# A change to a kernel

A Trainium2 kernel in Tile. Each change is traced through the code before it is run; then its result is given, and at the end why.

## The inputs

From the reference program:

~~~python
kernel_name = 'mk_xattn_ffn_d1_seqx_r2_db2d44'
~~~

The reference program's inputs, by name, type and shape:

~~~text
x: float32 [32, 512, 512]
ctx_1024: float32 [32, 512, 512]
L0_xattn_Wq: float32 [512, 512]
L0_xattn_bq: float32 [512]
L0_xattn_Wk: float32 [512, 512]
L0_xattn_bk: float32 [512]
L0_xattn_Wv: float32 [512, 512]
L0_xattn_bv: float32 [512]
L0_ffn_gate_weight: float32 [8, 512]
L0_ffn_ln_gamma: float32 [512]
L0_ffn_ln_beta: float32 [512]
L0_ffn_wi: float32 [8, 512, 2048]
L0_ffn_wo: float32 [8, 2048, 512]
L0_ffn_conf_w1: float32 [256, 512]
L0_ffn_conf_b1: float32 [256]
L0_ffn_conf_w2: float32 [1, 256]
L0_ffn_conf_b2: float32 [1]
L0_ffn_comp_w: float32 [1, 512]
L0_ffn_comp_b: float32 [1]
~~~

## The kernel

This version passes the check below. Parts that the changes do not touch are left out, as marked.

~~~python
import heapq
from contextlib import ExitStack
import numpy as np
import concourse.bass as bass
import concourse.tile as tile
from concourse import mybir
from concourse._compat import with_exitstack
from concourse.masks import make_identity
F32 = mybir.dt.float32
I32 = mybir.dt.int32
AF = mybir.ActivationFunctionType
ALU = mybir.AluOpType
AX = mybir.AxisListType
P = 128
B, S, D = 32, 512, 512
E, I = 8, 2048
CAP = 1024
TC = S // P
DC = D // P
IC = I // P
EPS = 1e-5
FILTER0 = float(np.exp(4.5j * np.arctan(np.log(1e-10))).real)
UNFILLED = float(1 << 20)
def _constants():
# ... lines 25 to 54 left out
    def parts(even, odd):
        even = even[0:P].reshape(P, 2, 2, P // 2).transpose(0, 2, 1, 3).reshape(P, 1, 2 * P)
        return np.concatenate([even, odd.reshape(2, P, 2 * P).transpose(1, 0, 2)], axis=1)
# ... lines 58 to 67 left out
    return {"fwd": f(fwd), "fwdq": f(fwdq), "inv": f(inv), "wave": f(wave)}, float(gain)
def _bc(ap, shape):
    return ap.to_broadcast(shape)
@with_exitstack
def tile_xattn_ffn(ctx: ExitStack, tc: tile.TileContext, a: dict, gain: float):
# ... lines 73 to 75 left out
    const = ctx.enter_context(tc.tile_pool(name="const", bufs=1))
    dram = ctx.enter_context(tc.tile_pool(name="dram", bufs=1, space=bass.MemoryType.DRAM))
    tokbuf = dram.tile([n_tok, D], F32, name="tokbuf")
    meta = [dram.tile([n_slot, 2], I32, name=f"meta{t}") for t in range(TC)]
    ident = const.tile([P, P], F32, name="ident")
    make_identity(nc, ident)
    gamma = const.tile([P, DC], F32, name="gamma")
    nc.sync.dma_start(gamma, a["gamma"])
    beta = const.tile([P, DC], F32, name="beta")
    nc.sync.dma_start(beta, a["beta"])
    marks = attention_and_routing(tc, a, gain, ident, gamma, beta, tokbuf, meta)
    experts(tc, a, ident, gamma, beta, tokbuf, meta, marks)
class Timeline:
    def __init__(self):
        self.heap, self.count = [], 0
    def at(self, t, f, *args):
        heapq.heappush(self.heap, (t, self.count, f, args))
        self.count += 1
    def steps(self, t, dt, gen):
        def step():
            for _ in gen:
                yield dt
        self.at(t, step)
    def run(self):
        while self.heap:
            t, _, f, args = heapq.heappop(self.heap)
            more = f if hasattr(f, "__next__") else f(*args)
            if f is not next and hasattr(more, "__next__"):
                wait = next(more, None)
                if wait is not None:
                    self.at(t + wait, more)
def in_order(tc, first):
    last = {}
    for ins in list(tc.nc.cur_bb.bb.instructions)[first:]:
        prev = last.get(ins.engine)
        if prev is not None:
            tc.add_manual_dep(
                ins, prev,
                mybir.DependencyInfo(mybir.DependencyClass.NoSync, mybir.DependencyReason.DATA),
                reason="planned order",
            )
        last[ins.engine] = ins.name
def rsqrt(nc, pool, x, n, name, most, tag):
    y = pool.tile([P, n], F32, tag=f"rs_y{tag}", bufs=1 + (tag == "n"), name=f"rs_{name}", padded_shape=[P, most])
    bits = pool.tile([P, n], I32, tag=f"rs_i{tag}", bufs=1 + (tag == "n"), name=f"rsi_{name}", padded_shape=[P, most])
    nc.vector.tensor_scalar(bits, x.bitcast(I32), 1, None, ALU.logical_shift_right)
    yield y
    nc.vector.tensor_scalar(y.bitcast(I32), bits, -1.0, float(0x5F3759DF), ALU.mult, ALU.add)
    yield y
    t = pool.tile([P, n], F32, tag=f"rs_t{tag}", bufs=1 + (tag == "n"), name=f"rst_{name}", padded_shape=[P, most])
    for _ in range(3):
        nc.vector.tensor_tensor(t, y, y, ALU.mult)
        yield y
        nc.vector.scalar_tensor_tensor(t, t, -0.5, x, ALU.mult, ALU.mult)
        yield y
        nc.vector.scalar_tensor_tensor(y, t, 1.5, y, ALU.add, ALU.mult)
        yield y
def exp(nc, pool, x, n, name, most):
    tile1 = lambda tag, dt: pool.tile([P, n], dt, tag=tag, name=f"{tag}_{name}", padded_shape=[P, most], bufs=1)
    ki, k, r, e, two = (
        tile1(t, d) for t, d in (("ex_i", I32), ("ex_k", F32), ("ex_r", F32), ("ex_e", F32), ("ex_2", I32))
    )
# ... lines 138 to 156 left out
def attention_and_routing(tc, a, gain, ident, gamma, beta, tokbuf, meta):
    nc = tc.nc
    x_in, ctx_in = a["x"], a["ctx"]
    H = TC // 2
    HS = S // 2
    L = P + 1
    Q = P // DC
    first = len(nc.cur_bb.bb.instructions)
    plan = Timeline()
    at, steps = plan.at, plan.steps
    ROW = 61.0
    base = [0.0] + [53.1 + ROW * b for b in range(B + 2)]
    end = base[B]
    marks = {}
    with ExitStack() as es:
        pool = lambda name, bufs, **kw: es.enter_context(tc.tile_pool(name=name, bufs=bufs, **kw))
# ... lines 173 to 179 left out
        prodp = pool("prodp", 1)
# ... lines 181 to 183 left out
        tokp = pool("tokp", 1)
        xzp = pool("xzp", 2)
        nyp = pool("nyp", 2)
        sm = pool("sm", 2)
# ... lines 188 to 192 left out
        tt = nc.vector.tensor_tensor
        tok_rows = lambda ap: ap.rearrange("(t p) d -> p t d", p=P)
        rows = lambda ap: ap.rearrange("(c p) n -> p c n", p=P)
        w = [{} for _ in range(B)]
        nmean, vsum, fac, off = (wp.tile([P, B, TC], F32, name=n) for n in ("nmean", "vsum", "fac", "off"))
        wave = wp.tile([P, TC], F32, name="wave")
        fwd = fwdp.tile([P, 1 + H, 2 * P], F32, name="fwd")
        fwdq = fwdp.tile([P, 1 + H, 2 * P], F32, name="fwdq")
        inv = wp.tile([P, 2, P + HS], F32, name="inv")
        wt = {n: wtp.tile([P, DC, D], F32, name=f"w{n}") for n in "kvq"}
        bias = dr.tile([3, 4, HS], F32, name="bias", bufs=1)
        plain = {}
        gate = wp.tile([P, DC, Q], F32, name="gate")
        four = wp.tile([P, E], F32, name="four")
        ones = wp.tile([P, P], F32, name="ones")
        tri = wp.tile([P, P], F32, name="tri")
        iota8 = wp.tile([P, TC, E], F32, name="iota8")
        iota8m = wp.tile([P, TC, E], F32, name="iota8m")
        itok = wp.tile([P, TC], F32, name="itok")
        empty = wp.tile([P, E * CAP // P, 2], I32, name="empty")
        before = [None] * (B + 1)
        def load_weight(n):
            p, tag = {"k": (resp, "r"), "v": (resp, "r"), "q": (tokp, "tok")}[n]
            plain[n] = p.tile([P, DC, D], F32, tag=tag, name=f"w{n}_plain")
            nc.sync.dma_start(plain[n], rows(a[f"w{n}"]))
        def turn_weight(n, h, copy):
            copy(
                wt[n][:, :, h * HS : (h + 1) * HS].rearrange("p c (f j) -> p c f j", j=2),
                plain[n].rearrange("p c (j h f) -> p c h f j", j=2, h=2)[:, :, h],
            )
        def offsets():
            plain = prodp.tile([1, 3, D], F32, tag="pb", name="bias_plain")
# ... lines 225 to 227 left out
            t = prodp.tile([1, 3, 4, HS], F32, tag="pa", name="bias_blocks")
# ... lines 229 to 237 left out
        def small_tables():
# ... lines 239 to 253 left out
            before[0] = sm.tile([P, TC + 1, E], F32, tag="before", name="before_0", bufs=2)
            nc.vector.memset(before[0][:, 0, :], 0.0)
        def load_stats(b):
            p, tag = (tokp, "tokT") if b == 1 else (xsp, "xs")
            w[b]["xs"] = p.tile([P, TC, D], F32, tag=tag, name=f"xs_{b}")
            nc.sync.dma_start(w[b]["xs"], tok_rows(x_in[b]))
        def stats(b, t0, t1):
            def sums(t):
                if t == 0:
                    w[b]["total"] = sm.tile([P, TC], F32, tag="total", name=f"total_{b}")
                x = w[b]["xs"][:, t, :]
                nc.scalar.activation(x, x, AF.Identity, accum_out=w[b]["total"][:, t : t + 1])
            def squares(t):
                x = w[b]["xs"][:, t, :]
                nc.scalar.activation(
                    x, x, AF.Square, bias=nmean[:, b, t : t + 1], accum_out=vsum[:, b, t : t + 1]
                )
# ... lines 271 to 274 left out
        def first_stats(t):
            if "mx" not in w[0]:
                w[0]["mx"] = sm.tile([P, TC, 2], F32, tag="mv", name="mx")
            mv = w[0]["mx"]
            st = sm.tile([P, 6], F32, tag="bnst", name=f"bx_{t}")
            nc.vector.bn_stats(st, w[0]["xs"][:, t, :])
            nc.vector.bn_aggr(mv[:, t, :], st)
            if t == TC - 1:
                nc.vector.tensor_scalar(nmean[:, 0, :], mv[:, :, 0], -1.0, None, ALU.mult)
                nc.vector.tensor_scalar(vsum[:, 0, :], mv[:, :, 1], float(D), None, ALU.mult)
        def factors(b0, b1):
            n = (b1 - b0) * TC
            most = 10 * TC
            flat = lambda ap: ap[:, b0:b1, :].rearrange("p b t -> p (b t)")
            tile1 = lambda tag: sm.tile([P, n], F32, tag=tag, name=f"{tag}_{b0}", padded_shape=[P, most], bufs=1)
            v, nm = flat(vsum), flat(nmean)
            arg = sm.tile([P, 2 * n], F32, tag="fa", name=f"fa_{b0}", padded_shape=[P, 2 * most], bufs=1)
            nc.vector.tensor_scalar(arg[:, 0:n], v, 1.0 / D, EPS, ALU.mult, ALU.add)
            yield
            nc.vector.tensor_scalar(arg[:, n:], v, 1e-30, None, ALU.add)
            yield
            for r in rsqrt(nc, sm, arg, 2 * n, f"f{b0}", 2 * most, "f"):
                yield
            rs, zr = r[:, 0:n], r[:, n : 2 * n]
            s0 = tile1("s")
            nc.vector.scalar_tensor_tensor(s0, v, -1.0, zr, ALU.mult, ALU.mult)
            yield
            tt(s0, s0, rs, ALU.mult)
            yield
            for s in exp(nc, sm, s0, n, f"{b0}", most):
                yield
            nc.vector.tensor_scalar(s, s, 1.0, None, ALU.add)
            yield
            nc.vector.reciprocal(s, s)
            yield
            u = tile1("u")
            for _ in range(10):
                nc.vector.tensor_scalar(u, s, -1.0, 1.0, ALU.mult, ALU.add)
                yield
                nc.vector.scalar_tensor_tensor(s, s, 3.9, u, ALU.mult, ALU.mult)
                yield
            nc.vector.tensor_scalar(s, s, -0.5, 0.1, ALU.add, ALU.mult)
            yield
            nc.vector.scalar_tensor_tensor(s, s, 1.0, rs, ALU.add, ALU.mult)
            yield
            shape = [P, b1 - b0, TC]
            tt(fac[:, b0:b1, :], s.rearrange("p (b t) -> p b t", t=TC), _bc(wave.unsqueeze(1), shape), ALU.mult)
            yield
            nc.gpsimd.tensor_tensor(flat(off), flat(fac), nm, ALU.mult)
            yield
        def load(b, n, src):
            w[b][n] = inp.tile([P, TC, D], F32, tag=n, name=f"{n}_{b}")
            nc.sync.dma_start(w[b][n], tok_rows(src[b]))
        def fold(b, n, tag, i, eng=nc.gpsimd):
            if i == 0:
                w[b][tag] = foldp.tile([P, 2, H, D], F32, tag=tag, name=f"{tag}_{b}")
            src, to = w[b][n], w[b][tag]
            out, l, r, op = (
                (to[:, 1], src[:, 0:H, :], src[:, H:TC, :], ALU.subtract),
                (src[:, 0:H, :], src[:, 0:H, :], src[:, H:TC, :], ALU.add),
                (to[:, 0, 0, :], src[:, 0, :], src[:, 1, :], ALU.add),
                (to[:, 0, 1, :], src[:, 0, :], src[:, 1, :], ALU.subtract),
            )[i]
            eng.tensor_tensor(out, l, r, op)
        def scale(b, t):
            x = w[b]["x"][:, t, :]
            nc.scalar.activation(
                x, x, AF.Identity, bias=off[:, b, t : t + 1], scale=fac[:, b, t : t + 1]
            )
        def forward(b, src, table, tag, t):
            def mm(dc):
                if dc == 0:
                    w[b][tag] = fp.tile([P, DC, S], F32, tag=tag, name=f"{tag}_{b}")
                w[b]["ps", tag, dc] = ps = ps_f.tile([P, S], F32, tag="psf", name=f"ps_{tag}_{b}_{dc}")
                even = ps[:, 0:HS].rearrange("p (r q f) -> p q r f", r=2, q=2)
                for i in range(H):
                    nc.tensor.matmul(
                        ps[:, HS:], w[b][src][:, 1, i, dc * P : (dc + 1) * P], table[:, 1 + i, :],
                        start=(i == 0), stop=(i == H - 1),
                    )
                for q in range(2):
                    nc.tensor.matmul(
                        even[:, q], w[b][src][:, 0, q, dc * P : (dc + 1) * P],
                        table[:, 0, q * P : (q + 1) * P].rearrange("p (r f) -> p r f", r=2),
                        start=True, stop=True,
                    )
            for dc in range(DC):
                at(t + 1.31 * dc, mm, dc)
                at(t + 1.31 * (dc + 1) + 0.05, lambda dc=dc: nc.scalar.copy(w[b][tag][:, dc, :], w[b]["ps", tag, dc]))
        def project(b, n, c, t0, t1, t_blk):
# ... lines 365 to 368 left out
            def mm(ri):
                if ri == 0:
                    w[b][key] = ps_p.tile([P, 2, D], F32, tag="psp", name=f"pp_{n}_{b}_{c}")
                for dc in range(DC):
                    lo = (c * 2 + ri) * P
                    nc.tensor.matmul(
                        w[b][key][:, ri, :], w[b][f][:, dc, lo : lo + P], wt[n][:, dc, :],
                        start=(dc == 0), stop=(dc == DC - 1),
                    )
            def nyquist():
                if "ny" not in w[b]:
                    w[b]["ny"] = nyp.tile([1, 3, D], F32, tag="ny", name=f"ny_{b}", bufs=1)
                nc.scalar.copy(w[b]["ny"][:, i, :], w[b][key][0:1, 1, :])
            def no_imaginary():
                row = w[b][key][0:1, 1, :]
                nc.scalar.activation(row, row, AF.Copy, scale=0.0)
            def halves():
                w[b]["xz", n, c] = xzp.tile([P, 2, HS], F32, tag="xz", name=f"xz_{n}_{b}_{c}")
                nc.scalar.copy(w[b]["xz", n, c][:, ::-1, :], w[b][key][:, :, HS:])
            def block(part, op):
                if ("blk", c) not in w[b]:
                    w[b]["blk", c] = blkp.tile(
                        [P, 3, 4, 2 * (P if c else L)], F32, tag=f"blk{c}", name=f"blk{c}_{b}"
                    )
                tt(blk()[:, part, 0 : 2 * P], w[b][key][:, :, 0:HS], w[b]["xz", n, c], op)
# ... lines 394 to 402 left out
        def nyquist_lanes(b, lo, hi, t, t_blk):
            n = hi - lo
            def out():
                w[b]["nyid", lo] = dr.tile([n, D], F32, tag=f"nyid{n}", name=f"nyid_{b}_{lo}")
                nc.sync.dma_start(
                    w[b]["nyid", lo].rearrange("n d -> (n d)").unsqueeze(0),
                    w[b]["ny"][:, lo:hi, :].rearrange("o n d -> o (n d)"),
                )
            def back():
                w[b]["nyi", lo] = nyp.tile([P, n, 2, 2], F32, tag="nyi", name=f"nyi_{b}_{lo}", padded_shape=[P, 3, 2, 2])
                with nc.allow_non_contiguous_dma(reason="one row"):
                    nc.sync.dma_start(
                        w[b]["nyi", lo], w[b]["nyid", lo].rearrange("n (h f j) -> f n h j", h=2, j=2)
                    )
            def offset():
                nc.gpsimd.dma_start(
                    w[b]["blk", 0][0:1, lo:hi, :, 0 : 2 * P], bias[lo:hi].unsqueeze(0), accum_op=ALU.add
                )
            def spread():
                lane = w[b]["nyi", lo]
                b5 = w[b]["blk", 0][:, lo:hi].rearrange("p n (r q) x -> p n r q x", r=2)[:, :, :, :, 2 * P :]
                nc.gpsimd.tensor_copy(b5[:, :, :, 0, :], lane)
                nc.gpsimd.tensor_copy(b5[:, :, 0, 1, :], lane[:, :, 0, :])
                nc.gpsimd.tensor_scalar(b5[:, :, 1, 1, :], lane[:, :, 1, :], -1.0, None, ALU.mult)
# ... lines 427 to 430 left out
        def matrix_product(b, c, second):
# ... lines 432 to 437 left out
            ab = [
                prodp.tile([P, 16 * L], F32, tag=tag, name=f"{tag}_{name}")[:, 0 : 16 * n].rearrange(
# ... lines 440 to 466 left out
            o = blkp.tile([P, 8 * L], F32, tag="prod", name=f"o_{name}", bufs=2)
# ... lines 468 to 474 left out
        def components(b, c):
            if c == 0:
                w[b]["y"] = yp.tile([P, 2, 2, D], F32, tag="y", name=f"y_{b}")
            o5 = w[b]["o", c].rearrange("p (r q) (f j) -> p r q j f", r=2, j=2)
            if c == 0:
                lane = w[b]["nyo"] = nyp.tile([P, 2, 2], F32, tag="nyo", name=f"nyo_{b}")
# ... lines 481 to 490 left out
        def nyquist_row(b, t):
            def out():
                w[b]["nyod"] = dr.tile([P, 4], F32, tag="nyod", name=f"nyod_{b}")
                nc.sync.dma_start(w[b]["nyod"], w[b]["nyo"].rearrange("p j h -> p (j h)"))
            def back():
                with nc.allow_non_contiguous_dma(reason="one row"):
                    marks["row"] = nc.sync.dma_start(
                        w[b]["y"][0:1, 0, 1, :].rearrange("o (g f) -> o g f", f=P),
                        w[b]["nyod"].rearrange("f (o g) -> o g f", o=1),
                    )
            at(t, out)
            at(t + 2.1, back)
        def inverse_even(b):
            for q in range(2):
                w[b]["ps", q] = ps_f.tile([P, D], F32, tag="psf", name=f"even_{b}_{q}")
            for ri in range(2):
                for q in range(2):
                    k = slice(q * P // 2, (q + 1) * P // 2)
                    nc.tensor.matmul(
                        w[b]["ps", q], inv[k, ri, 0:P], w[b]["y"][k, 0, ri, :], start=(ri == 0), stop=(ri == 1)
                    )
        def second(b):
            w[b]["r"] = resp.tile([P, TC, D], F32, tag="r", name=f"r_{b}")
            nc.scalar.copy(w[b]["r"][:, 1, :], w[b]["ps", 1])
        def even(b, t):
            r = w[b]["r"]
            tt(r[:, t, :], w[b]["ps", 0], r[:, 1, :], (ALU.add, ALU.subtract)[t])
        def inverse_odd(b, t):
            w[b]["ps", t] = ps = ps_f.tile([P, D], F32, tag="psf", name=f"odd_{b}_{t}")
            for ri in range(2):
                nc.tensor.matmul(
                    ps, inv[:, ri, (1 + t) * P : (2 + t) * P], w[b]["y"][:, 1, ri, :], start=(ri == 0), stop=(ri == 1)
                )
        def odd(b, t, h, last=False):
            r = w[b]["r"]
            part = r[:, (h if last else 0) * H + t, :]
            tt(r[:, h * H + t, :], part, w[b]["ps", t], (ALU.add, ALU.subtract)[h])
        def add_input(b):
            nc.gpsimd.dma_start(w[b]["r"], tok_rows(x_in[b]), accum_op=ALU.add)
        def residual(b, t_even, t_odd, t_input):
            at(t_even, inverse_even, b)
            at(t_even + 1.85, second, b)
            at(t_even + 2.55, even, b, 0)
            at(t_even + 3.15, even, b, 1)
            for t in range(H):
                at(t_odd + 1.75 * t, inverse_odd, b, t)
                at(t_odd + 1.75 * (t + 1) + 0.1, odd, b, t, 1)
                at(t_odd + 1.75 * (t + 1) + 0.7, odd, b, t, 0)
            at(t_input, add_input, b)
        def residual_last(b, t_even, t_odd):
            def copy(t):
                r = w[b]["r"]
                nc.scalar.copy(r[:, H + t, :], r[:, t, :])
            at(t_even, inverse_even, b)
            at(t_even + 1.85, second, b)
            for t in range(H):
                at(t_even + 2.55 + 0.6 * t, even, b, t)
                at(t_even + 3.2 + 0.7 * t, copy, t)
                at(t_odd + 1.75 * t, inverse_odd, b, t)
                s = t_odd + 1.75 * (t + 1) + 0.1
                at(s, odd, b, t, 0, True)
                at(s + 0.6, odd, b, t, 1, True)
                at(s + 1.2, bn, b, t)
                at(s + 1.9, bn, b, H + t)
            at(t_even + 4.7, add_input, b)
        def bn(b, t):
            if "mv" not in w[b]:
                w[b]["mv"] = sm.tile([P, TC, 2], F32, tag="mv", name=f"mv_{b}")
            st = sm.tile([P, 6], F32, tag="bnst", name=f"bn_{b}_{t}")
            nc.vector.bn_stats(st, w[b]["r"][:, t, :])
            nc.vector.bn_aggr(w[b]["mv"][:, t, :], st)
        def norms(b):
            mv = w[b]["mv"]
            arg = sm.tile([P, 2, TC], F32, tag="na", name=f"na_{b}")
            nc.vector.tensor_scalar(arg[:, 0, :], mv[:, :, 1], EPS, None, ALU.add)
            yield
            nc.vector.scalar_tensor_tensor(arg[:, 1, :], arg[:, 0, :], EPS, mv[:, :, 1], ALU.mult, ALU.add)
            yield
            for r in rsqrt(nc, sm, arg.rearrange("p a t -> p (a t)"), 2 * TC, f"n{b}", 2 * TC, "n"):
                yield
            r = r.rearrange("p (a t) -> p a t", a=2)
            w[b]["rs"] = r[:, 1, :]
            w[b]["nm"] = nm = sm.tile([P, 2, TC], F32, tag="nb", name=f"nb_{b}")
            marks["norms"] = nc.vector.scalar_tensor_tensor(
                nm, r, -1.0, _bc(mv[:, :, 0].unsqueeze(1), [P, 2, TC]), ALU.mult, ALU.mult
            )
            yield
            w[b]["one"] = one = sm.tile([P, TC], F32, tag="n1", name=f"n1_{b}")
            nc.gpsimd.tensor_scalar(one, r[:, 0, :], 1.0, None, ALU.add)
            yield
        def token(b, t):
            if t == 0:
                w[b]["tok"] = tokp.tile([P, TC, D], F32, tag="tok", name=f"tok_{b}")
            nc.scalar.activation(
                w[b]["tok"][:, t, :], w[b]["r"][:, t, :], AF.Identity,
                bias=w[b]["nm"][:, 1, t : t + 1], scale=w[b]["rs"][:, t : t + 1],
            )
        def result(b, t):
            r = w[b]["r"][:, t, :]
            nc.scalar.activation(
                r, r, AF.Identity, bias=w[b]["nm"][:, 0, t : t + 1], scale=w[b]["one"][:, t : t + 1]
            )
        def store(b, to, n):
            marks[n, b] = nc.sync.dma_start(tok_rows(to[b * S : (b + 1) * S, :]), w[b][n])
        def transposes(b, dc, ts, psum=None):
            if "tokT" not in w[b]:
                w[b]["tokT"] = tokp.tile([P, DC, S], F32, tag="tokT", name=f"tokT_{b}")
            if ("pt", dc) not in w[b]:
                w[b]["pt", dc] = psum() if psum else ps_t.tile([P, S], F32, tag="pst", name=f"pt_{b}_{dc}")
            for t in ts:
                nc.tensor.transpose(
                    w[b]["pt", dc][:, t * P : (t + 1) * P], w[b]["tok"][:, t, dc * P : (dc + 1) * P], ident
                )
        def turned(b, dc, vector=False):
            to, ps = w[b]["tokT"][:, dc, :], w[b]["pt", dc]
            g, o = gamma[:, dc : dc + 1], beta[:, dc : dc + 1]
            if vector:
                nc.vector.tensor_scalar(to, ps, g, o, ALU.mult, ALU.add)
            else:
                nc.scalar.activation(to, ps, AF.Identity, bias=o, scale=g)
        def logits(b):
            w[b]["lp"] = ps_t.tile([P, S], F32, tag="pst", name=f"lp_{b}")
            for dc in range(DC):
                nc.tensor.matmul(
                    w[b]["lp"][dc * Q : (dc + 1) * Q, :], gate[:, dc, :], w[b]["tokT"][:, dc, :],
                    start=True, stop=True,
                )
        def shares(b):
            w[b]["lps"] = w[b]["tokT"][:, 0, :]
            nc.scalar.copy(w[b]["lps"], w[b]["lp"])
        def add_shares(b):
            w[b]["lg"] = ps_s.tile([P, TC, E], F32, tag="pss", name=f"lg_{b}")
            for t in range(TC):
                nc.tensor.matmul(
                    w[b]["lg"][:, t, :], w[b]["lps"][:, t * P : (t + 1) * P], four, start=True, stop=True
                )
        def choose(b):
            shape = [P, TC, E]
            tile8 = lambda n: sm.tile(shape, F32, tag=n, name=f"{n}_{b}")
            tile1 = lambda n: sm.tile([P, TC], F32, tag=n, name=f"{n}_{b}")
            bc = lambda ap: _bc(ap.unsqueeze(2), shape)
            lg = w[b]["lg"]
            mx = tile1("mx")
            nc.vector.tensor_reduce(mx, lg, AX.X, ALU.max)
            yield
            d = tile8("d")
            tt(d, lg, bc(mx), ALU.subtract)
            ex = tile8("ex")
            nc.scalar.activation(ex, d, AF.Exp)
            d8 = tile8("d8")
            yield
            nc.vector.tensor_scalar(d8, d, 0.0, float(-E), ALU.is_ge, ALU.mult)
            yield
            tt(d8, d8, iota8, ALU.add)
            yield
            w[b]["top"] = top = tile1("top")
            nc.vector.tensor_reduce(top, d8, AX.X, ALU.min)
            yield
            w[b]["hot"] = hot = tile8("hot")
            tt(hot, iota8m, bc(top), ALU.is_equal)
            yield
            for t in range(TC):
                tt(before[b][:, t + 1, :], before[b][:, t, :], hot[:, t, :], ALU.add)
                yield
            w[b]["row"] = row = sm.tile([P, TC, 2], I32, tag="row", name=f"row_{b}")
            nc.vector.tensor_scalar(row[:, :, 0], itok, float(b * S), None, ALU.add)
            yield
            den = tile1("den")
            nc.vector.tensor_reduce(den, ex, AX.X, ALU.add)
            yield
            nc.vector.reciprocal(row.bitcast(F32)[:, :, 1], den)
            yield
            nc.vector.tensor_scalar(top, top, float(E), float(CAP), ALU.add, ALU.mult)
            yield
        def ranks(b):
            w[b]["rk"] = rk = ps_s.tile([P, TC, E], F32, tag="pss", name=f"rk_{b}")
            flat = lambda ap: ap.rearrange("p t e -> p (t e)")
            nc.tensor.matmul(flat(rk), tri, flat(w[b]["hot"]), start=True, stop=False)
            nc.tensor.matmul(flat(rk), ones, flat(before[b][:, 0:TC, :]), start=False, stop=True)
        def place(b):
            hot, top = w[b]["hot"], w[b]["top"]
            tt(hot, w[b]["rk"], hot, ALU.mult)
            yield
            rank = sm.tile([P, TC], F32, tag="rank", name=f"rank_{b}")
            nc.vector.tensor_reduce(rank, hot, AX.X, ALU.add)
            yield
            tt(top, top, rank, ALU.add)
            yield
            nc.vector.tensor_scalar(rank, rank, float(CAP), UNFILLED, ALU.is_ge, ALU.mult)
            yield
            w[b]["slot"] = slot = sm.tile([P, TC], I32, tag="slot", name=f"slot_{b}")
            marks["slot"] = tt(slot, top, rank, ALU.add)
            yield
        def count(b):
            if b + 1 < B:
                before[b + 1] = sm.tile([P, TC + 1, E], F32, tag="before", name=f"before_{b + 1}", bufs=2)
                nc.vector.tensor_copy(before[b + 1][:, 0, :], before[b][:, TC, :])
        def scatter(b):
            for t in range(TC):
                nc.gpsimd.indirect_dma_start(
                    out=meta[t],
                    out_offset=bass.IndirectOffsetOnAxis(ap=w[b]["slot"][:, t : t + 1], axis=0),
                    in_=w[b]["row"][:, t, :],
                    in_offset=None,
                    bounds_check=E * CAP - 1,
                    oob_is_err=False,
                )
        pair = {}
        def two(dc):
            if dc % 2 == 0:
                pair[dc // 2] = ps_p.tile([P, 2, S], F32, tag="psp", name=f"pt_pair_{dc // 2}")
            return pair[dc // 2][:, dc % 2, :]
# ... lines 703 to 731 left out
        for b in range(2, B):
            ahead += [(b, 19.4, 36.6)] + [(b, 47.0, 55.0)] * (b < 11)
        for b, (row, t0, t1) in zip(range(2, B), ahead):
            stats(b, base[row] + t0, base[row] + t1)
            if b + 1 < B:
                at(base[row] + t1 + 3.0, load_stats, b + 1)
        steps(14.5, 0.21, factors(0, 2))
        steps(51.2, 0.5, factors(2, 4))
        for b0, b1 in ((4, 7), (7, 13), (13, 23), (23, B)):
            two_rows = b0 > 7
            chain = factors(b0, b1)
            for r in range(b0 - 2 - two_rows, b0 - 1):
                for i in range(30 if two_rows else 60):
                    at(base[r] + 36.0 + (1.1 if two_rows else 0.55) * i, next, chain, None)
        for b in range(B):
            o = base[b]
            last = b == B - 1
            if b == 0:
                for i in range(4):
                    at((-3.6, -2.5, -1.4, -0.8)[i], fold, 0, "ctx", "cs", i, nc.vector)
                    at((29.6, 30.7, 31.8, 32.4)[i], fold, 0, "x", "qs", i, nc.vector)
                for t in range(TC):
                    at(26.6 + 0.74 * t, scale, 0, t)
            if b + 1 < B:
                tx, tc_, tq, tq2 = {0: (40.2, 35.0, 43.5, 45.7), 1: (35.2, 29.0, 38.3, 43.9)}.get(
                    b, (10.7, 11.0, 19.5, 31.0)
                )
                for t in range(TC):
                    at(o + tx + 0.74 * t, scale, b + 1, t)
                for i in range(4):
                    at(o + tc_ + (0.0, 2.8, 5.6, 7.0)[i], fold, b + 1, "ctx", "cs", i)
                    at(
                        o + (tq, tq + 2.8, tq2, tq2 + 1.4)[i] - (0.0, 1.7, 0.0, 0.8)[i] * (b == 0),
                        fold, b + 1, "x", "qs", i, (nc.gpsimd, nc.vector)[b == 0],
                    )
                if b + 2 < B:
                    at(o + tc_ + 8.5, load, b + 2, "ctx", ctx_in)
                    at(o + tq2 + 2.9, load, b + 2, "x", x_in)
            forward(b, "cs", fwd, "cf", o)
            if b == 0:
                times = {"k0": (5.9, 9.35, 14.6), "v0": (12.8, 16.25, 21.5), "k1": (19.7, 23.15, 27.4)}
                times |= {"v1": (26.6, 30.05, 34.3), "q0": (39.3, 42.75, 48.0), "q1": (46.2, 49.65, 53.9)}
                forward(0, "qs", fwdq, "qf", 33.5)
            else:
                times = {"k0": (10.5, 13.95, 19.2), "q0": (17.4, 21.8, 27.0), "v0": (25.65, 29.55, 34.8)}
                times |= {"k1": (36.2, 43.9, 47.6), "q1": (47.3, 50.65, 54.8), "v1": (54.15, 57.6, 68.2)}
                if last:
                    times |= {"v1": (54.15, 59.4, 64.4)}
                forward(b, "qs", fwdq, "qf", o + 5.25)
# ... lines 781 to 793 left out
            nyquist_row(b, o + pt[2] + 0.7)
            steps(o + pt[3], 1.05, matrix_product(b, 1, False))
            steps(o + pt[4], 1.05, matrix_product(b, 1, True))
            steps(o + pt[5], 0.6, components(b, 1))
            o1, o2 = base[b + 1], base[b + 2]
            if not last:
                residual(b, o1 + 33.5, o1 + 40.4, o1 + 46.0)
            if b < B - 2:
                for t in range(TC):
                    at(o1 + 59.8 + 0.7 * t, bn, b, t)
                    at(o2 + 13.7 + 0.74 * t, token, b, t)
                    at(o2 + 50.4 + 0.74 * t, result, b, t)
                steps(o2 + 2.3, 0.5, norms(b))
                at(o2 + 16.8, store, b, tokbuf, "tok")
                at(o2 + 53.5, store, b, a["out"], "r")
                for dc, (t0, t1) in enumerate(((21.3, 21.8), (25.2, 26.9), (29.1, 29.6), (33.0, 33.9))):
                    at(o2 + t0, transposes, b, dc, range(TC))
                    at(o2 + t1, turned, b, dc)
                at(o2 + 35.2, logits, b)
                at(o2 + 36.3, shares, b)
                at(o2 + 39.65, add_shares, b)
                steps(o2 + 44.5, 0.4, choose(b))
                at(o2 + 51.5, count, b)
                at(o2 + 54.1, ranks, b)
                steps(o2 + 55.2, 0.35, place(b))
                at(o2 + 57.2, scatter, b)
            elif b == B - 2:
                for t in range(TC):
                    at(end + 14.9 + 0.7 * t, bn, b, t)
                    at(end + 20.8 + 0.72 * t, token, b, t)
                    at(end + 35.0 + 0.72 * t, result, b, t)
                steps(end + 17.7, 0.18, norms(b))
                at(end + 23.7, store, b, tokbuf, "tok")
                at(end + 38.0, store, b, a["out"], "r")
                for dc in range(DC):
                    other = lambda dc=dc: ps_p.tile([P, 2, S], F32, tag="psp", name=f"pt_{B - 2}_{dc}")[:, 0, :]
                    at(end + 23.7 + 0.9 * dc, transposes, b, dc, range(TC), other if dc % 2 else None)
                    at(end + 24.3 + 0.9 * dc, turned, b, dc)
                at(end + 27.6, logits, b)
                at(end + 28.0, shares, b)
                at(end + 28.6, add_shares, b)
                steps(end + 29.2, 0.17, choose(b))
                at(end + 31.2, ranks, b)
                at(end + 32.2, count, b)
                steps(end + 32.3, 0.2, place(b))
                at(end + 33.4, scatter, b)
            else:
                residual_last(b, o + 57.6, end + 15.0)
                steps(end + 21.6, 0.25, norms(b))
                for t in range(TC):
                    at(end + 25.5 + 0.72 * t, token, b, t)
                    at(end + 38.5 + 0.72 * t, result, b, t)
                    for dc in range(DC):
                        at(end + 28.8 + 0.72 * t, transposes, b, dc, (t,), lambda dc=dc: two(dc))
                at(end + 28.4, store, b, tokbuf, "tok")
                at(end + 41.4, store, b, a["out"], "r")
                for dc in range(DC):
                    at(end + 31.8 + 0.7 * (dc // 2), turned, b, dc, dc % 2 == 1)
                at(end + 33.3, logits, b)
                at(end + 34.4, shares, b)
                at(end + 35.1, add_shares, b)
                steps(end + 35.5, 0.22, choose(b))
                at(end + 37.9, ranks, b)
                steps(end + 38.9, 0.22, place(b))
                at(end + 40.1, scatter, b)
        plan.run()
        in_order(tc, first)
        return marks
P1, P2, P3, P4, P5, P6, P7 = (0, 0), (1, 2), (6, 3), (3, 6), (4, 4), (5, 5), (2, 1)
def sums_a(nc, s):
    tt = nc.vector.tensor_tensor
    tt(s(4), s(2), s(3), ALU.add)
    tt(s(5), s(4), s(0), ALU.subtract)
    tt(s(6), s(1), s(5), ALU.subtract)
    return tt(s(2), s(0), s(2), ALU.subtract)
def sums_b(nc, s):
    tt = nc.vector.tensor_tensor
    tt(s(4), s(1), s(0), ALU.subtract)
    tt(s(5), s(3), s(4), ALU.subtract)
    tt(s(6), s(2), s(5), ALU.subtract)
    tt(s(1), s(3), s(1), ALU.subtract)
def block_product(nc, psum, temp, name, lhs, rhs, k, out=(None,) * 4, then=(None,) * 4):
    tt = nc.vector.tensor_tensor
    def product(n, which):
        to = psum.tile([P, 2, 256], F32, tag="r", name=f"r{n}_{name}")
        a, b = which
        for m in range(2):
            for i in range(k):
                nc.tensor.matmul(to[:, m, :], lhs(a, m, i), rhs(b, i), start=(i == 0), stop=(i == k - 1))
        return to
    tile = lambda tag, **kw: temp.tile([P, 2, 256], F32, tag=tag, name=f"{tag}_{name}", **kw)
    c = list(out)
    def result(i, place, x, y):
        c[i] = place if c[i] is None else c[i]
        tt(c[i], x, y, ALU.add)
        if then[i] is not None:
            then[i]()
# ... lines 891 to 902 left out
def experts(tc, a, ident, gamma, beta, tokbuf, meta, marks):
    nc = tc.nc
    after = lambda i: tc.issue_after(getattr(i, "ins", i))
    n_tok = B * S
    SC = CAP // P
    H = min(512, CAP)
    HC = H // P
    G = 4
    N = 256
    with ExitStack() as es:
        pool = lambda name, bufs, **kw: es.enter_context(tc.tile_pool(name=name, bufs=bufs, **kw))
        wip = pool("wip", 1)
# ... lines 915 to 922 left out
        def load_wi(e, g):
            t = wip.tile([P, 7, 2, N], F32, tag=f"wi{g}", name=f"wi_{e}_{g}")
            for h in range(2):
                cut = a["wi"][e][:, (h * G + g) * N : (h * G + g + 1) * N]
                nc.sync.dma_start(
                    t[:, 2 * h : 2 * h + 2].rearrange("p s k i -> p (s k) i"),
                    cut.rearrange("(c p) i -> p c i", p=P),
                )
            return t
        def sum_wi(t):
            sums_a(nc, lambda s: t[:, s])
            return t
        def load_wo(e):
            t = [wop.tile([P, 2 * G, N], F32, tag=f"wo{s}", name=f"wo_{e}_{s}") for s in range(7)]
            for s in range(4):
                i, d = divmod(s, 2)
                cut = a["wo"][e][i * I // 2 : (i + 1) * I // 2, d * N : (d + 1) * N]
                nc.sync.dma_start(t[s], cut.rearrange("(k p) d -> p k d", p=P))
            return t
        def sum_wo(t):
            for h in range(2):
                sums_b(nc, lambda s: t[s][:, h * G : (h + 1) * G])
            return t
# ... lines 946 to 950 left out
        ms = gp.tile([P, TC, E * SC, 2], I32, tag="g", name="ms")
# ... lines 952 to 956 left out
        both = gp.tile([P, 2, E * SC, 2], I32, tag="g", name="both")
        tid = mp.tile([P, E, SC], I32, name="tid")
        wgt = mp.tile([P, E, SC], F32, name="wgt")
        for to, src, mid, op in (
            (tid, ms[:, :, :, 0], both[:, :, :, 0], ALU.min),
            (wgt, ms.bitcast(F32)[:, :, :, 1], both.bitcast(F32)[:, :, :, 1], ALU.max),
        ):
            nc.vector.tensor_tensor(mid, src[:, 0:2], src[:, 2:4], op)
            nc.vector.tensor_tensor(to.rearrange("p e c -> p (e c)"), mid[:, 0], mid[:, 1], op)
        gid = mp.tile([P, E, SC], I32, name="gid")
        nc.vector.tensor_scalar(gid, tid, float(n_tok - 1), None, ALU.min)
        def gather(e, half):
            toks = []
            for c in range(half * HC, (half + 1) * HC):
                t = gp.tile([P, D], F32, tag="g", name=f"g_{e}_{c}")
# ... lines 972 to 981 left out
        def turn(e, half, toks):
            t = tp.tile([P, 7, 2, N], F32, tag="xt", name=f"xt_{e}_{half}")
            for dc in range(DC):
                pt = ps_x.tile([P, H], F32, tag="psx", name=f"ept_{e}_{half}_{dc}")
# ... lines 986 to 996 left out
        def finish(e, half, c):
            for s in range(HC):
                h, m = divmod(s, 2)
                col = half * HC + s
                o = gp.tile([P, D], F32, tag="g", name=f"o_{e}_{col}")
# ... lines 1002 to 1017 left out
        for e in range(E):
            for half in range(CAP // H):
# ... lines 1020 to 1022 left out
                for g in range(G):
                    h = hp.tile([P, 7, 2, N], F32, tag=f"h{g}", name=f"h_{e}_{half}_{g}")
# ... lines 1025 to 1048 left out
def _build(inputs):
    import concourse.bacc as bacc
    table, gain = _constants()
    g = lambda name: np.ascontiguousarray(inputs[name])
    t = lambda name: np.ascontiguousarray(np.asarray(inputs[name]).T)
    arrays = {
        "x": g("x"),
        "ctx": g("ctx_1024"),
        "wq": t("L0_xattn_Wq"),
        "wk": t("L0_xattn_Wk"),
        "wv": t("L0_xattn_Wv"),
        "bq": g("L0_xattn_bq").reshape(1, D),
        "bk": g("L0_xattn_bk").reshape(1, D),
        "bv": g("L0_xattn_bv").reshape(1, D),
        "gate": t("L0_ffn_gate_weight"),
        "gamma": np.ascontiguousarray(g("L0_ffn_ln_gamma").reshape(DC, P).T),
        "beta": np.ascontiguousarray(g("L0_ffn_ln_beta").reshape(DC, P).T),
        "wi": g("L0_ffn_wi"),
        "wo": g("L0_ffn_wo"),
        **table,
    }
    nc = bacc.Bacc("TRN2", target_bir_lowering=False, num_devices=1)
    args = {
        n: nc.dram_tensor(f"in_{n}", v.shape, mybir.dt.from_np(v.dtype), kind="ExternalInput").ap()
        for n, v in arrays.items()
    }
    args["out"] = nc.dram_tensor("out_0", (B * S, D), F32, kind="ExternalOutput").ap()
    with tile.TileContext(nc) as tc:
        tile_xattn_ffn(tc, args, gain)
    return nc, {f"in_{n}": v for n, v in arrays.items()}
def kernel(**inputs):
    from concourse.bass_utils import run_bass_kernel_spmd as run
    nc, arrays = _build(inputs)
    r = run(nc, [arrays], core_ids=[0])
    return r.results[0]["out_0"].reshape(B, S, D)
~~~

## The check

Each version is built for the chip and then run in the instruction-level simulator with its race detector on. The run must end, and the outputs must be finite and agree with the reference within bounds. A version can fail by a data race, a semaphore race, a deadlock, NaN or inf, wrong values, a read of memory that it has not written, or a refusal by the build. The simulator fills memory that was never written with NaN and refuses most reads of bytes that still belong to an earlier tile. Tile gives a tile its slot at its first write; tiles of one tag take their slots in the order in which the code first writes them, while other ready work may be reordered; a deadlock over slots is found when the kernel is built.

## Change 1, to the kernel above

~~~diff
--- before.py
+++ after.py
@@ -320,22 +320,26 @@
             shape = [P, b1 - b0, TC]
             tt(fac[:, b0:b1, :], s.rearrange("p (b t) -> p b t", t=TC), _bc(wave.unsqueeze(1), shape), ALU.mult)
             yield
-            nc.gpsimd.tensor_tensor(flat(off), flat(fac), nm, ALU.mult)
+            tt(flat(off), flat(fac), nm, ALU.mult)
             yield
         def load(b, n, src):
             w[b][n] = inp.tile([P, TC, D], F32, tag=n, name=f"{n}_{b}")
             nc.sync.dma_start(w[b][n], tok_rows(src[b]))
-        def fold(b, n, tag, i, eng=nc.gpsimd):
+        def fold(b, n, tag, i):
             if i == 0:
                 w[b][tag] = foldp.tile([P, 2, H, D], F32, tag=tag, name=f"{tag}_{b}")
             src, to = w[b][n], w[b][tag]
-            out, l, r, op = (
-                (to[:, 1], src[:, 0:H, :], src[:, H:TC, :], ALU.subtract),
-                (src[:, 0:H, :], src[:, 0:H, :], src[:, H:TC, :], ALU.add),
-                (to[:, 0, 0, :], src[:, 0, :], src[:, 1, :], ALU.add),
-                (to[:, 0, 1, :], src[:, 0, :], src[:, 1, :], ALU.subtract),
-            )[i]
-            eng.tensor_tensor(out, l, r, op)
+            if i == 0:
+                tt(to[:, 1], src[:, 0:H, :], src[:, H:TC, :], ALU.subtract)
+            else:
+                tt(to[:, 0, i - 1, :], src[:, 0, :], src[:, 1, :], (ALU.add, ALU.subtract)[i - 1])
+        def fold_sum(b, n):
+            src = w[b][n]
+            upper = src[:, H:TC, :] if n == "x" else tok_rows(ctx_in[b])[:, H:TC, :]
+            nc.gpsimd.dma_start(src[:, 0:H, :], upper, accum_op=ALU.add)
+        def fold_sum_now(b, n):
+            src = w[b][n]
+            tt(src[:, 0:H, :], src[:, 0:H, :], src[:, H:TC, :], ALU.add)
         def scale(b, t):
             x = w[b]["x"][:, t, :]
             nc.scalar.activation(
@@ -522,9 +526,31 @@
                     ps, inv[:, ri, (1 + t) * P : (2 + t) * P], w[b]["y"][:, 1, ri, :], start=(ri == 0), stop=(ri == 1)
                 )
         def odd(b, t, h, last=False):
+            if "sum" not in w[b]:
+                w[b]["sum"] = sm.tile([P, TC], F32, tag="sum", name=f"sum_{b}")
             r = w[b]["r"]
             part = r[:, (h if last else 0) * H + t, :]
-            tt(r[:, h * H + t, :], part, w[b]["ps", t], (ALU.add, ALU.subtract)[h])
+            to = h * H + t
+            nc.vector.scalar_tensor_tensor(
+                r[:, to, :], part, 1.0, w[b]["ps", t], ALU.mult, (ALU.add, ALU.subtract)[h],
+                accum_out=w[b]["sum"][:, to : to + 1],
+            )
+        def means(b, last=False):
+            w[b]["ng"] = sm.tile([P, TC], F32, tag="ng", name=f"ng_{b}")
+            if last:
+                nc.vector.tensor_scalar(w[b]["ng"], w[b]["sum"], -1.0 / D, None, ALU.mult)
+            else:
+                nc.vector.scalar_tensor_tensor(
+                    w[b]["ng"], w[b]["sum"], -1.0 / D, nmean[:, b, :], ALU.mult, ALU.add
+                )
+        def square(b, t):
+            if "sq" not in w[b]:
+                w[b]["sq"] = sm.tile([P, TC], F32, tag="sq", name=f"sq_{b}")
+            if t == 0:
+                w[b]["junk"] = tokp.tile([P, TC, D], F32, tag="tok", name=f"junk_{b}")
+            nc.scalar.activation(
+                w[b]["junk"][:, t, :], w[b]["r"][:, t, :], AF.Square, bias=w[b]["ng"][:, t : t + 1], accum_out=w[b]["sq"][:, t : t + 1]
+            )
         def add_input(b):
             nc.gpsimd.dma_start(w[b]["r"], tok_rows(x_in[b]), accum_op=ALU.add)
         def residual(b, t_even, t_odd, t_input):
@@ -536,6 +562,7 @@
                 at(t_odd + 1.75 * t, inverse_odd, b, t)
                 at(t_odd + 1.75 * (t + 1) + 0.1, odd, b, t, 1)
                 at(t_odd + 1.75 * (t + 1) + 0.7, odd, b, t, 0)
+            at(t_input, means, b)
             at(t_input, add_input, b)
         def residual_last(b, t_even, t_odd):
             def copy(t):
@@ -550,33 +577,23 @@
                 s = t_odd + 1.75 * (t + 1) + 0.1
                 at(s, odd, b, t, 0, True)
                 at(s + 0.6, odd, b, t, 1, True)
-                at(s + 1.2, bn, b, t)
-                at(s + 1.9, bn, b, H + t)
             at(t_even + 4.7, add_input, b)
-        def bn(b, t):
-            if "mv" not in w[b]:
-                w[b]["mv"] = sm.tile([P, TC, 2], F32, tag="mv", name=f"mv_{b}")
-            st = sm.tile([P, 6], F32, tag="bnst", name=f"bn_{b}_{t}")
-            nc.vector.bn_stats(st, w[b]["r"][:, t, :])
-            nc.vector.bn_aggr(w[b]["mv"][:, t, :], st)
+            at(t_odd + 5.0, means, b, True)
         def norms(b):
-            mv = w[b]["mv"]
             arg = sm.tile([P, 2, TC], F32, tag="na", name=f"na_{b}")
-            nc.vector.tensor_scalar(arg[:, 0, :], mv[:, :, 1], EPS, None, ALU.add)
-            yield
-            nc.vector.scalar_tensor_tensor(arg[:, 1, :], arg[:, 0, :], EPS, mv[:, :, 1], ALU.mult, ALU.add)
+            nc.vector.tensor_scalar(arg[:, 0, :], w[b]["sq"], 1.0 / D, EPS, ALU.mult, ALU.add)
+            yield
+            nc.vector.tensor_scalar(arg[:, 1, :], w[b]["sq"], (1.0 + EPS) / D, EPS * EPS, ALU.mult, ALU.add)
             yield
             for r in rsqrt(nc, sm, arg.rearrange("p a t -> p (a t)"), 2 * TC, f"n{b}", 2 * TC, "n"):
                 yield
             r = r.rearrange("p (a t) -> p a t", a=2)
             w[b]["rs"] = r[:, 1, :]
             w[b]["nm"] = nm = sm.tile([P, 2, TC], F32, tag="nb", name=f"nb_{b}")
-            marks["norms"] = nc.vector.scalar_tensor_tensor(
-                nm, r, -1.0, _bc(mv[:, :, 0].unsqueeze(1), [P, 2, TC]), ALU.mult, ALU.mult
-            )
+            marks["norms"] = tt(nm, r, _bc(w[b]["ng"].unsqueeze(1), [P, 2, TC]), ALU.mult)
             yield
             w[b]["one"] = one = sm.tile([P, TC], F32, tag="n1", name=f"n1_{b}")
-            nc.gpsimd.tensor_scalar(one, r[:, 0, :], 1.0, None, ALU.add)
+            nc.vector.tensor_scalar(one, r[:, 0, :], 1.0, None, ALU.add)
             yield
         def token(b, t):
             if t == 0:
@@ -737,36 +754,34 @@
                 at(base[row] + t1 + 3.0, load_stats, b + 1)
         steps(14.5, 0.21, factors(0, 2))
         steps(51.2, 0.5, factors(2, 4))
-        for b0, b1 in ((4, 7), (7, 13), (13, 23), (23, B)):
-            two_rows = b0 > 7
-            chain = factors(b0, b1)
-            for r in range(b0 - 2 - two_rows, b0 - 1):
-                for i in range(30 if two_rows else 60):
-                    at(base[r] + 36.0 + (1.1 if two_rows else 0.55) * i, next, chain, None)
+        steps(base[2] + 3.0, 1.1, factors(4, 7))
+        steps(base[5] + 3.0, 1.1, factors(7, 13))
+        steps(base[10] + 5.0, 1.9, factors(13, 23))
+        steps(base[20] + 5.0, 1.9, factors(23, B))
         for b in range(B):
             o = base[b]
             last = b == B - 1
             if b == 0:
-                for i in range(4):
-                    at((-3.6, -2.5, -1.4, -0.8)[i], fold, 0, "ctx", "cs", i, nc.vector)
-                    at((29.6, 30.7, 31.8, 32.4)[i], fold, 0, "x", "qs", i, nc.vector)
+                for n, tag, t0 in (("ctx", "cs", -3.6), ("x", "qs", 29.6)):
+                    at(t0, fold, 0, n, tag, 0)
+                    at(t0 + 1.1, fold_sum_now, 0, n)
+                    at(t0 + 2.2, fold, 0, n, tag, 1)
+                    at(t0 + 2.8, fold, 0, n, tag, 2)
                 for t in range(TC):
                     at(26.6 + 0.74 * t, scale, 0, t)
             if b + 1 < B:
-                tx, tc_, tq, tq2 = {0: (40.2, 35.0, 43.5, 45.7), 1: (35.2, 29.0, 38.3, 43.9)}.get(
-                    b, (10.7, 11.0, 19.5, 31.0)
+                tx, tc0, tc1, tx0, tx1 = {0: (40.2, 34.0, 47.5, 43.5, 45.7), 1: (35.2, 29.0, 43.0, 39.0, 52.0)}.get(
+                    b, (10.7, 8.0, 24.2, 14.2, 28.2)
                 )
                 for t in range(TC):
                     at(o + tx + 0.74 * t, scale, b + 1, t)
-                for i in range(4):
-                    at(o + tc_ + (0.0, 2.8, 5.6, 7.0)[i], fold, b + 1, "ctx", "cs", i)
-                    at(
-                        o + (tq, tq + 2.8, tq2, tq2 + 1.4)[i] - (0.0, 1.7, 0.0, 0.8)[i] * (b == 0),
-                        fold, b + 1, "x", "qs", i, (nc.gpsimd, nc.vector)[b == 0],
-                    )
-                if b + 2 < B:
-                    at(o + tc_ + 8.5, load, b + 2, "ctx", ctx_in)
-                    at(o + tq2 + 2.9, load, b + 2, "x", x_in)
+                for n, tag, t0, t1, src in (("ctx", "cs", tc0, tc1, ctx_in), ("x", "qs", tx0, tx1, x_in)):
+                    at(o + t0, fold, b + 1, n, tag, 0)
+                    at(o + t0 + 1.1, fold_sum_now if (b, n) == (0, "x") else fold_sum, b + 1, n)
+                    at(o + t1, fold, b + 1, n, tag, 1)
+                    at(o + t1 + 0.6, fold, b + 1, n, tag, 2)
+                    if b + 2 < B:
+                        at(o + t1 + 1.2, load, b + 2, n, src)
             forward(b, "cs", fwd, "cf", o)
             if b == 0:
                 times = {"k0": (5.9, 9.35, 14.6), "v0": (12.8, 16.25, 21.5), "k1": (19.7, 23.15, 27.4)}
@@ -800,10 +815,10 @@
                 residual(b, o1 + 33.5, o1 + 40.4, o1 + 46.0)
             if b < B - 2:
                 for t in range(TC):
-                    at(o1 + 59.8 + 0.7 * t, bn, b, t)
+                    at(o2 + 1.0 + 1.31 * t, square, b, t)
                     at(o2 + 13.7 + 0.74 * t, token, b, t)
                     at(o2 + 50.4 + 0.74 * t, result, b, t)
-                steps(o2 + 2.3, 0.5, norms(b))
+                steps(o2 + 6.0, 0.45, norms(b))
                 at(o2 + 16.8, store, b, tokbuf, "tok")
                 at(o2 + 53.5, store, b, a["out"], "r")
                 for dc, (t0, t1) in enumerate(((21.3, 21.8), (25.2, 26.9), (29.1, 29.6), (33.0, 33.9))):
@@ -819,10 +834,10 @@
                 at(o2 + 57.2, scatter, b)
             elif b == B - 2:
                 for t in range(TC):
-                    at(end + 14.9 + 0.7 * t, bn, b, t)
+                    at(end + 3.0 + 0.9 * t, square, b, t)
                     at(end + 20.8 + 0.72 * t, token, b, t)
                     at(end + 35.0 + 0.72 * t, result, b, t)
-                steps(end + 17.7, 0.18, norms(b))
+                steps(end + 15.0, 0.2, norms(b))
                 at(end + 23.7, store, b, tokbuf, "tok")
                 at(end + 38.0, store, b, a["out"], "r")
                 for dc in range(DC):
@@ -839,6 +854,8 @@
                 at(end + 33.4, scatter, b)
             else:
                 residual_last(b, o + 57.6, end + 15.0)
+                for t in range(TC):
+                    at(end + 20.1 + 0.7 * t, square, b, t)
                 steps(end + 21.6, 0.25, norms(b))
                 for t in range(TC):
                     at(end + 25.5 + 0.72 * t, token, b, t)
~~~

### Trace

1. Hunks in order.
 - `factors`: the `off` product moves from GpSimd to Vector.
 - `fold` loses its `eng` parameter. The half sum becomes `fold_sum`, an accumulating GpSimd DMA into `src[:, 0:H, :]`, or `fold_sum_now` on Vector.
 - `odd`: `scalar_tensor_tensor` with `accum_out` into a new sm tile "sum".
 - New `means` (sm tag "ng"). New `square` (sm tag "sq", and `junk` in tokp under tag "tok").
 - `residual` and `residual_last`: `means` calls are added; `bn` is removed.
 - `norms`: reads "sq" and "ng"; `one` moves to Vector.
 - Schedule: new start times for `factors`, folds, loads and `norms`. `square` runs at o2+1.0 (b < 30), end+3.0 (b = 30) and end+20.1 (b = 31).

2. `off` on Vector: `tt(flat(off), flat(fac), nm, ALU.mult)` has three SBUF operands on all 128 partitions, and follows the Vector write of `fac`. Its reader is `scale` on ScalarE, which Tile orders by the tile's access history. Closed.

3. Folds, trip b=2 (batch 3). `scale(3, t)` runs at o+10.7 to 12.92, `fold` 0 of x at o+14.2, `fold_sum` at 15.3, `fold` 1 and 2 at 28.2 and 28.8, and the load of x for batch 4 at 29.4. For ctx: 8.0, 9.1, 24.2, 24.8, and the load at 25.4. Does fold 0 still see unsummed halves? It is traced before `fold_sum`, so the DMA is held by a WAR dependency.
 For x, the upper half comes from the scaled tile. For ctx, it comes from DRAM `tok_rows(ctx_in[b])[:, H:TC, :]`, which equals the loaded data because ctx is not scaled. An accumulating DMA must go by GpSimd, as the Trainium skill's DMA page requires, and no cast is involved.
 Trip b=0, x: scale 40.2 to 42.42, fold 43.5, sum 44.6, folds 45.7 and 46.3. The order is right.

4. The `odd` sums. For `residual`, t=0: h=1 at 42.25, h=0 at 42.85; t=1: 44.0 and 44.6; `means` at 46.0. Columns written are 2, 0, 3, 1, so all four are written before `means` reads. The two inputs are one SBUF and one PSUM operand, so the limit of one PSUM tensor input holds. `means` gives -sum/D plus `nmean`, which is minus the mean of the x that `add_input` adds next. The mean is right.
 For the last batch, `add_input` comes before `odd` (end of row, o+62.3), so the sum already holds x. `last=True` omits `nmean`, and `odd` ends at end+15+3.6+0.6 = end+19.2, before `means` at end+20.0.

5. `norms` arithmetic: sq/D+EPS is var+EPS. The second argument, sq*(1+EPS)/D + EPS*EPS, equals (var+EPS)*EPS+var. `nm` is r times minus mean. All three match the old formulas.

6. `factors` start earlier, e.g. (4,7) at base[2]+3 instead of base[2]+36. Are nmean and vsum of those batches ready by then? The start of the `ahead` list is in omitted lines, so this stays undecided and the verdict does not rest on it.

7. The "tok" slot. `tokp = pool("tokp", 1)` and neither `tok` nor `junk` gives `bufs`, so `tok_b` and `junk_b` share one slot. Middle trip b=10: junk_10 is written at base[12]+1.0, 2.31, 3.62, 4.93. The earlier owner tok_9 was last read by transposes at base[11]+33.0 and by its store. tok_10 starts at base[12]+13.7, after the last square. The owners do not interleave.
 First trip b=0: the earlier owner is `wq_plain` in tokp; its copy times are in omitted lines, but the printed loop needs `wt["q"]` within row 0.

8. Same slot at the end. b=30: junk_30 at end+3.0 to 5.7; tok_29's last transpose is at base[31]+33.0, long before. Closed for that one.
 b=31: `at(end + 20.1 + 0.7 * t, square, b, t)` gives end+20.1, 20.8, 21.5, 22.2. b=30: `at(end + 20.8 + 0.72 * t, token, b, t)` gives end+20.8, 21.52, 22.24, 22.96.
 The order of first writes to "tok" is therefore junk_30, junk_31 (20.1), tok_30 (20.8), tok_31 (25.5). The order of ScalarE instructions is square(31,0), then token(30,0) and square(31,1) around 20.8 in either order, then square(31,2), token(30,1), square(31,3), token(30,2), token(30,3).

9. Does tok_30 get the slot? Its first write is token(30,0), and it needs junk_31 released. Release depends on all accessors of junk_31, the last being square(31,3) at end+22.2. Could the scheduler pull square(31,2) and square(31,3) ahead of token(30,0)?
 `in_order(tc, first)` runs after `plan.run()` and adds `tc.add_manual_dep(ins, prev, ...)` for each instruction on the previous one of its engine. So square(31,3) must follow token(30,1), square(31,2) and token(30,0). The cycle is: token(30,0) waits for the release of junk_31, the release waits for square(31,3), and square(31,3) waits for token(30,0). Both are ScalarE ACTIVATEs, so no other engine can break it.
 The tie at 20.8 changes nothing, since squares 2 and 3 are later in either case.

10. Could a second slot exist? The tag's other users are `load_weight` for q with tag "tok" and `token`, neither with `bufs`; the pool's count is 1. "tokT" is another tag. No printed line gives a second slot, so the cycle stands and the build meets it while allocating.

11. Remaining: `norms(31)` starts at `steps(end + 21.6, 0.25, norms(b))`. Its first instruction reads all four columns of `w[31]["sq"]` at 21.6, and the second at 21.85, while column 3 is written by square(31,3) at 22.2. In program order the read precedes the write, so no RAW edge is made and column 3 is not yet written when it is read. The bn code ended by end+20.5, so this gap is new. It is a second certain fault, but it shows only in a run.
 For b=30: squares end at 5.7 and norms start at end+15.0. For b<30: squares end at 4.93 and norms start at 6.0. Both are in order.

12. "sq", "sum" and "ng" have sm's 2 buffers. ng_b is written at base[b+1]+46 and last read about base[b+2]+12; ng_{b+1} comes at base[b+2]+46. No pressure there.

13. Ranking: the slot cycle on "tok" holds on every schedule and is found when the kernel is built, ahead of the read of the unwritten "sq" column, which needs the simulator. The earlier `factors` starts are undecidable but could also matter only at run time. The forecast is a deadlock at build over junk_31 and tok_30.

Verdict before the run: it deadlocks (chance of passing: 3 in 100).

### Result

The version deadlocked.

~~~text
DeadlockException: Deadlock detected!
Tile wi_1_0_13724 (needed by I-13725, InstDMACopy from kernel.py::944) is waiting for a slot of tag 'wi0' of pool 'wip' (bufs=1); all of that tag's slots are held by wi_0_0_12978.
Tile wi_1_1_13731 (needed by I-13732, InstDMACopy from kernel.py::944) is waiting for a slot of tag 'wi1' of pool 'wip' (bufs=1); all of that tag's slots are held by wi_0_1_12981.
Tile wi_1_2_13738 (needed by I-13739, InstDMACopy from kernel.py::944) is waiting for a slot of tag 'wi2' of pool 'wip' (bufs=1); all of that tag's slots are held by wi_0_2_12984.
Tile wi_1_3_13745 (needed by I-13746, InstDMACopy from kernel.py::944) is waiting for a slot of tag 'wi3' of pool 'wip' (bufs=1); all of that tag's slots are held by wi_0_3_12987.
Tile tok_30_12723 (needed by I-12724, InstActivation from kernel.py::601) is waiting for a slot of tag 'tok' of pool 'tokp' (bufs=1); all of that tag's slots are held by junk_31_12721.
If the tiles on a line above must be live at the same time, raise bufs= for their tag or give some of them another tag.
  line 1098, in kernel: nc, arrays = _build(inputs)
  line 1093, in _build: with tile.TileContext(nc) as tc:
~~~

## Trying a fix

Steps 8 and 9 found this: tok_30_12723 waits for the slot of tag 'tok' in tokp (bufs=1), held by junk_31_12721. The four wi_1 waits behind wi_0 slots follow from it. In this patch the squares of batch 31 all precede token(30, 0), which also closes step 11.

~~~diff
--- before.py
+++ after.py
@@ -856,5 +856,5 @@
                 residual_last(b, o + 57.6, end + 15.0)
                 for t in range(TC):
-                    at(end + 20.1 + 0.7 * t, square, b, t)
+                    at(end + 20.1 + 0.2 * t, square, b, t)
                 steps(end + 21.6, 0.25, norms(b))
                 for t in range(TC):
~~~

The squares now run at end+20.1 to end+20.7, after `means` at 20.0 and the last `odd` at 19.2, before token(30, 0) at 20.8 and norms(31) at 21.6. The junk_31 tile is finished before tok_30 starts, and all sq columns are written before they are read. No space is added. What remains is what the build error hid: the earlier `factors` starts, which rest on left-out lines, and the sums by `accum_out` where `odd` subtracts. Chance of passing: 80 in 100.

The patched version passed the check.

The pass confirms that with the squares of batch 31 at end+20.1 to end+20.7 the build gets its slots and the outputs agree; it was not run on a chip. The patch cures the fault for the check and keeps every part of the change. It gives up the planned interleaving of batch 31's squares with batch 30's `token` calls, all of which are on ScalarE. Giving batch 31's `junk` another tag would also break the slot cycle, but it would leave the early read of step 11. The link from the stall to the `wi` waits rests partly on left-out lines.

## Why change 1 failed

The rule that decides is Tile's: a slot is held until every accessor of its tile is done. `in_order` adds the other half, because an engine cannot take a later planned instruction first. Before the change `bn` wrote only small sm tiles, so 'tok' in this phase went from one `token` batch to the next and no scratch tile stood between.

The second fault, which no run reached, has its own rule: a read traced before the write gets no dependency on it, so the order of the calls must already be right.

On a chip. The build stops while the instructions are being ordered, so no program exists and nothing reaches a chip.

The trace in hindsight. The forecast was right, by the true cause: step 9, resting on the times in step 8, found the cycle that the message names. Step 11's second fault was not run by itself; the patched version removes it too, since the last square is now at end+20.7 and `norms` still starts at end+21.6. Step 6 and the `wq_plain` part of step 7 rested on left-out lines. The pass shows that the earlier `factors` starts, the shared 'tok' slot and the sums by `accum_out`, all of which the patched version keeps, do not fail the check. Steps 8 and 9 decide, and they hold.

To carry over. When a scratch tile is put on a one-slot tag that another batch's tile uses, list both tiles' first and last accesses in the planned order: if the later tile's first write must come before an access of the earlier tile, by the pinned order of one engine or by a chain of dependencies over several, the slot can never be released.
